# Softmax weights of the edge loop: exponentials also written to PSUM, message multiply reads them there

A Trainium2 kernel in raw Bass, reviewed for correctness before it was run.

## The reference

~~~python
import numpy as np
import jax
import jax.numpy as jnp
def _softmax(x, axis=-1):
    return jax.nn.softmax(x, axis=axis)
def _gelu(x):
    return jax.nn.gelu(x, approximate=True)
def _silu(x):
    return jax.nn.silu(x)
def _sigmoid(x):
    return jax.nn.sigmoid(x)
def _layernorm(x, axis=-1, eps=1e-05):
    m = jnp.mean(x, axis=axis, keepdims=True)
    v = jnp.var(x, axis=axis, keepdims=True)
    return (x - m) / jnp.sqrt(v + eps)
def _scatter_add(tgt, idx, src, axis=0):
    return tgt.at[idx].add(src)
def _segment_sum(src, seg, n):
    return jax.ops.segment_sum(src, seg, n)
kernel_name = 'mk_gnn_resnorm_d1_gnn_r8_8547be'
def setup_inputs(seed: int=0):
    np.random.seed(seed)
    _w = jnp.asarray
    def _rec_inputs():
        import jax
        import jax.numpy as jnp
        _gk = jax.random.key(seed)
        x = -0.0001006 + 1 * jax.random.normal(jax.random.fold_in(_gk, 1), (12500, 96), jnp.float32)
        _s = jax.random.randint(jax.random.fold_in(_gk, 2), (200000,), 0, 12500, jnp.int32)
        _d = jax.random.randint(jax.random.fold_in(_gk, 3), (200000,), 0, 12500, jnp.int32)
        _loop = jnp.arange(12500, dtype=jnp.int32)
        src = jnp.concatenate([_s, _d, _loop])
        dst = jnp.concatenate([_d, _s, _loop])
        _o = jnp.argsort(dst, stable=True)
        src = src[_o]
        dst = dst[_o]
        edge_attr_96 = 5.93493e-05 + 1.00006 * jax.random.normal(jax.random.fold_in(_gk, 11), (412500, 96), jnp.float32)
        return (x, src, dst, edge_attr_96)
    x, src, dst, edge_attr_96 = _rec_inputs()
    def _L0_gnn_setup():
        import jax, jax.numpy as jnp
        import numpy as np
        N_NODES = 6250
        N_EDGES = 100000
        IN_DIM = 96
        NUM_HEADS = 8
        HEAD_DIM = IN_DIM // NUM_HEADS
        key = jax.random.key(seed)
        ks = jax.random.split(key, 11)
        s = 1.0 / np.sqrt(IN_DIM)
        return {'x': jax.random.normal(ks[0], (N_NODES, IN_DIM), dtype=jnp.float32), 'edge_index': jax.random.randint(ks[1], (2, N_EDGES), 0, N_NODES, dtype=jnp.int64), 'edge_attr': jax.random.normal(ks[2], (N_EDGES, IN_DIM), dtype=jnp.float32), 'Wq': jax.random.normal(ks[3], (IN_DIM, IN_DIM), dtype=jnp.float32) * s, 'bq': jax.random.normal(ks[4], (IN_DIM,), dtype=jnp.float32) * s, 'Wk': jax.random.normal(ks[5], (IN_DIM, IN_DIM), dtype=jnp.float32) * s, 'bk': jax.random.normal(ks[6], (IN_DIM,), dtype=jnp.float32) * s, 'We': jax.random.normal(ks[7], (IN_DIM, IN_DIM), dtype=jnp.float32) * s, 'be': jax.random.normal(ks[8], (IN_DIM,), dtype=jnp.float32) * s, 'Wv': jax.random.normal(ks[9], (IN_DIM, IN_DIM), dtype=jnp.float32) * s, 'bv': jax.random.normal(ks[10], (IN_DIM,), dtype=jnp.float32) * s}
    _L0_gnn_all = _L0_gnn_setup()
    _L0_gnn_in = {k: v for k, v in _L0_gnn_all.items() if k in ('Wq', 'bq', 'Wk', 'bk', 'We', 'be', 'Wv', 'bv')}
    del _L0_gnn_all
    return {'x': x, 'src': src, 'dst': dst, 'edge_attr_96': edge_attr_96, 'L0_gnn_Wq': _L0_gnn_in['Wq'], 'L0_gnn_bq': _L0_gnn_in['bq'], 'L0_gnn_Wk': _L0_gnn_in['Wk'], 'L0_gnn_bk': _L0_gnn_in['bk'], 'L0_gnn_We': _L0_gnn_in['We'], 'L0_gnn_be': _L0_gnn_in['be'], 'L0_gnn_Wv': _L0_gnn_in['Wv'], 'L0_gnn_bv': _L0_gnn_in['bv']}
def reference(x, src, dst, edge_attr_96, L0_gnn_Wq, L0_gnn_bq, L0_gnn_Wk, L0_gnn_bk, L0_gnn_We, L0_gnn_be, L0_gnn_Wv, L0_gnn_bv):
    import jax
    import jax.numpy as jnp
    def _L0_gnn_ref(x, edge_index, edge_attr, Wq, bq, Wk, bk, We, be, Wv, bv):
        import jax, jax.numpy as jnp
        import numpy as np
        N_NODES = 6250
        N_EDGES = 100000
        IN_DIM = 96
        NUM_HEADS = 8
        HEAD_DIM = IN_DIM // NUM_HEADS
        N = x.shape[0]
        H, D = (NUM_HEADS, HEAD_DIM)
        Q_h = (x @ Wq + bq).reshape(N, H, D)
        K_h = (x @ Wk + bk).reshape(N, H, D)
        V_h = (x @ Wv + bv).reshape(N, H, D)
        E = (edge_attr @ We + be).reshape(-1, H, D)
        src_idx = edge_index[0]
        dst_idx = edge_index[1]
        src = K_h[src_idx]
        dest = Q_h[dst_idx]
        score = src * dest / jnp.sqrt(jnp.asarray(D, x.dtype))
        score = score * E
        score = jnp.exp(jnp.clip(score.sum(-1, keepdims=True), -5.0, 5.0))
        msg = V_h[src_idx] * score
        wV = jax.ops.segment_sum(msg, dst_idx, num_segments=N)
        Z = jax.ops.segment_sum(score, dst_idx, num_segments=N)
        h_out = wV / (Z + 1e-06)
        return h_out.reshape(N, H * D)
    edge_index = jnp.stack([src, dst])
    x = _layernorm(x + _L0_gnn_ref(x, edge_index, edge_attr_96, L0_gnn_Wq, L0_gnn_bq, L0_gnn_Wk, L0_gnn_bk, L0_gnn_We, L0_gnn_be, L0_gnn_Wv, L0_gnn_bv), axis=-1)
    return x
_drawn_inputs = setup_inputs
def setup_inputs(seed=0):
    import zlib
    import numpy as np
    out = dict(_drawn_inputs(seed))
    spreads = {}
    factors = {}
    for name, (base, spread) in spreads.items():
        noise = np.random.default_rng([zlib.crc32(name.encode()), seed]).standard_normal(out[name].shape)
        drawn = base * np.exp(spread * noise) if base else spread * noise
        out[name] = jnp.asarray(drawn.astype(out[name].dtype))
    for name, factor in factors.items():
        out[name] = (out[name] * factor).astype(out[name].dtype)
    return out
~~~

## The kernel before

This version passed the check below.

Parts that the change does not touch are left out, as marked.

~~~python
from contextlib import ExitStack
import concourse.bass as bass
from concourse import mybir
ALU = mybir.AluOpType
ACT = mybir.ActivationFunctionType
AX_X = mybir.AxisListType.X
F32 = mybir.dt.float32
BF16 = mybir.dt.bfloat16
I32 = mybir.dt.int32
I16 = mybir.dt.int16
P = 128
HEADS = 8
G = 4
CHUNK = P * G
WIN = 32
WIN_SHIFT = 5
PARTS = 3
SUM_LAG = 5
DEPTH = 4
MSG_RING = 8
OUT_RING = 8
TURN_DST = 9
SQ = 32
SEL = WIN * PARTS
SEL_READ = 106
SEL_LOAD = 102
RING = 8
HALF = RING // 2
EA_RING = 16
EA_GROUP = 4
EA_AHEAD = 16
IDX_RING = 16
IDX_GROUP = 4
IDX_AHEAD = 8
FREE_ROUNDS = 4
NP = 125
NP16 = 112
BATCH = 4
NOWHERE = -1.0e6
def at_least(engine, sem, value):
    if not (isinstance(value, int) and value <= 0):
        engine.wait_ge(sem, value)
def run_steps(engine, step, chunks, lag, round_values=None, lead=0, unroll=RING, ahead=0):
# ... lines 44 to 47 left out
        values = [None] * unroll if round_values is None else round_values(i)
        for u in range(unroll):
            step(i * unroll + u, u, values[u])
    for s in range(rounds * unroll, chunks + lag):
        step(s, s % unroll, None)
def run_batches(engine, step, batches, lag, shift=0, unroll=4):
    rounds = (batches - 1 - shift) // unroll
    for b in range(unroll + shift):
        step(b, b % unroll)
    with engine.Fori(1, rounds) as i:
        for u in range(unroll):
            step(i * unroll + u + shift, (u + shift) % unroll)
    for b in range(rounds * unroll + shift, batches + lag):
        step(b, b % unroll)
def gnn_kernel(nc, x, src, dst, edge_attr, Wq, bq, Wk, bk, We, be, Wv, bv, out):
    N, D = x.shape
    E = src.shape[0]
    HD = D // HEADS
    DA = D + 1
    DZ = D + HEADS
    C = (E + CHUNK - 1) // CHUNK
    FULL = E // CHUNK
    DUP = C * CHUNK - E
    NQ = 115
    NJ = FULL // NQ
    TILES = N // NP
    N_PAD = (N + WIN + P - 1) // P * P
    QSCALE = float(HD) ** -0.5
    EPS_LN = 1e-5
    assert NQ * NJ == FULL and FULL == C - 1 and NP * TILES == N
    BATCHES = TILES // BATCH
    assert TILES % BATCH == 0 and BATCHES % 4 == 1 and 1 << WIN_SHIFT == WIN
    assert N_PAD < 1 << 15 and SEL <= P
    assert G * D + WIN <= 512 and D % SQ == 0 and P % SQ == 0 and BATCH * max(DZ, NP) <= 512 and NQ * G <= 512 and BATCH % 2 == 0
    kv_dram = nc.dram_tensor("kv_table", (N, 2 * D), F32)
    q_dram = nc.dram_tensor("q_table", (N_PAD * PARTS, D), BF16)
    dst16_dram = nc.dram_tensor("dst_by_chunk", (C * CHUNK,), I16)
    base_dram = nc.dram_tensor("chunk_base", (C,), I32)
    extra_dram = nc.dram_tensor("chunk_extra_windows", (C,), I32)
    with ExitStack() as ctx:
        def sb(name, shape, dt=F32):
            return ctx.enter_context(nc.sbuf_tensor(name, shape, dt))
        def sem(name):
            return ctx.enter_context(nc.semaphore(name))
        iota_i = sb("iota_i", [P, P], I32)
        part_i = sb("part_i", [P, 1], I32)
        iota = sb("iota", [P, P])
        part = sb("part", [P, 1])
        sel_row_i = sb("sel_row_i", [P, 1], I32)
        sel_row = sb("sel_row", [P, 1])
        ident = sb("ident", [P, P])
        w_kvq = sb("w_kvq", [DA, 3 * D])
        w_e = sb("w_e", [DA, D])
        kv_mem = sb("kv_mem", [P, RING * G * 2 * D])
        kv = kv_mem[:, :].rearrange("p (c g d) -> p c g d", g=G, d=2 * D)
        x_in = kv_mem[:, 0:4 * BATCH * D].rearrange("p (u j d) -> p u j d", j=BATCH, d=D)
        kv_out = kv_mem[:, 4 * BATCH * D:12 * BATCH * D].rearrange("p (u j d) -> p u j d", j=BATCH, d=2 * D)
        ea_mem = sb("ea_mem", [P, EA_RING * CHUNK])
        ea = ea_mem[0:D, :].rearrange("p (c e) -> p c e", e=CHUNK)
        src_nat = ea_mem[0:NQ, 0:NJ * CHUNK]
        dst16 = ea_mem[0:NQ, NJ * CHUNK:NJ * CHUNK * 3 // 2].bitcast(I16)
        q_out = ea_mem[:, NJ * CHUNK * 3 // 2:NJ * CHUNK * 3 // 2 + 2 * BATCH * PARTS * D].bitcast(BF16).rearrange(
            "p (u j k d) -> p u j k d", j=BATCH, k=PARTS, d=D)
        msg_mem = sb("msg_mem", [P, MSG_RING * G * DZ])
        msg = msg_mem[:, :].rearrange("p (c g f) -> p c g f", g=G, f=DZ)
        q_rest = msg_mem[:, 0:2 * BATCH * D].rearrange("p (u j d) -> p u j d", j=BATCH, d=D)
        zero = sb("zero", [P, 1])
# ... lines 115 to 117 left out
        spare = sb("spare", [P, NJ * CHUNK])
        dst_nat = spare[0:NQ, 0:NJ * CHUNK]
        dst_end_row = kv_mem[0:1, 12 * BATCH * D:12 * BATCH * D + CHUNK].bitcast(I32)
        dst16_end = kv_mem[0:1, 12 * BATCH * D + CHUNK:12 * BATCH * D + CHUNK * 3 // 2].bitcast(I16)
# ... lines 122 to 127 left out
        base_tab = sb("base_tab", [1, C], I32)
        extra_tab = sb("extra_tab", [1, C], I32)
        most = sb("most", [1, 1], I32)
        base_all = sb("base_all", [P, C], I32)
        minus_id = sb("minus_id", [SEL, C])
        rel = sb("rel", [P, C * G])
        src_tab = sb("src_tab", [P, C * G])
        dst_b = sb("dst_b", [SEL_LOAD, RING, CHUNK], I16)
        q_win = sb("q_win", [SEL_READ, RING, D], BF16)
        src_idx = sb("src_idx", [P, IDX_RING, G], I32)
        eaT = sb("eaT", [DA, DEPTH, CHUNK])
        away = sb("away", [SEL, 2, CHUNK], BF16)
        ohT = sb("ohT", [SEL, MSG_RING, CHUNK], BF16)
        oh = sb("oh", [P, DEPTH, G, WIN])
        kqe = sb("kqe", [P, G, D])
        raw_score = sb("raw_score", [P, G * HEADS])
        score = sb("score", [P, 2, G * HEADS])
        f_node_id = sb("f_node_id", [SEL, 1])
        f_ohT = away[:, 0, :]
        f_rel = sb("f_rel", [P, G])
        f_oh = oh[:, 0, :, :]
        x_res = spare[:, 0:4 * BATCH * D].rearrange("p (u j d) -> p u j d", j=BATCH, d=D)
        y = kv_mem[:, 0:OUT_RING * BATCH * D].rearrange("p (u j d) -> p u j d", j=BATCH, d=D)
        z_inv = sb("z_inv", [P, 2, BATCH, HEADS])
        y_stats = sb("y_stats", [P, 2, BATCH, 6])
        mean_var = sb("mean_var", [P, 2, BATCH, 2])
        eps = sb("eps", [P, 1])
        std = sb("std", [P, 2, BATCH])
        std_inv = sb("std_inv", [P, 2, BATCH])
        shift = sb("shift", [P, 2, BATCH])
        bank = [ctx.enter_context(nc.psum_tensor(f"bank{i}", [P, 512], F32)) for i in range(8)]
        e_ps = [bank[i][:, 0:G * D] for i in range(DEPTH)]
        sum_ps = [bank[i][0:DZ, G * D:G * D + WIN] for i in range(DEPTH)]
        q_ps = bank[DEPTH:2 * DEPTH]
        iota_made = sem("iota_made")
        ident_step = sem("ident_step")
        ident_ready = sem("ident_ready")
        ones_ready = sem("ones_ready")
        zero_set = sem("zero_set")
        w_kvq_in = sem("w_kvq_in")
        w_e_in = sem("w_e_in")
        dst_in = sem("dst_in")
        src_in = sem("src_in")
        src_end_in = sem("src_end_in")
        src_float = sem("src_float")
        src_turned = sem("src_turned")
        src_made = sem("src_made")
        ends_in = sem("ends_in")
        pad_zeroed = sem("pad_zeroed")
        x_in_landed = [sem(f"x_in_landed{i}") for i in range(4)]
        x_turned = sem("x_turned")
        x_copied = sem("x_copied")
        kv_done = sem("kv_done")
        kv_evac = sem("kv_evac")
        kv_stored = [sem(f"kv_stored{i}") for i in range(4)]
        w_q_scaled = sem("w_q_scaled")
        q_done = sem("q_done")
        q_first = sem("q_first")
        q_first_off = sem("q_first_off")
        q_second = sem("q_second")
        q_parts_ready = sem("q_parts_ready")
        pad_stored = sem("pad_stored")
        q_stored = [sem(f"q_stored{i}") for i in range(4)]
        range_step = sem("range_step")
        range_ready = sem("range_ready")
        range_stored = sem("range_stored")
        dst_float = sem("dst_float")
# ... lines 195 to 215 left out
        score_ready = sem("score_ready")
        exp_done = sem("exp_done")
        msg_ready = sem("msg_ready")
        acc_added = sem("acc_added")
        f_ea_in = sem("f_ea_in")
# ... lines 221 to 260 left out
        NODE_PARTS = [(0, NP16), (NP16, NP)]
# ... lines 262 to 271 left out
        IN_TAB = "these tables hold a chunk's least destination and how many further windows it has"
# ... lines 273 to 299 left out
        def load_edges(engine, s, g):
# ... lines 301 to 303 left out
            for edge, slot, chunks in parts:
                for k in range(0, D, SQ):
                    engine.dma_start(ea[k:k + SQ, slot:slot + chunks, :].rearrange("i c (b f) -> i (c b) f", f=SQ),
                                     edge_attr[bass.ds(edge, chunks * CHUNK), k:k + SQ].rearrange(
                                         "(b i) f -> i b f", i=SQ)).then_inc(ea_in[g], 16)
        def landed_edges(engine, c, u):
            if isinstance(c, int):
                last = c // EA_GROUP == (C - 1) // EA_GROUP
                engine.wait_ge(ea_in[u // EA_GROUP], 16 * (D // SQ) * (c // EA_RING + (2 if last else 1)))
            else:
                engine.wait_ge(ea_in[u // EA_GROUP], (c - u) * (16 * (D // SQ) // EA_RING) + 16 * (D // SQ))
        def load_destinations(engine, s, h):
            count = min(HALF, C - s) if isinstance(s, int) else HALF
            engine.dma_start(dst_b[:, h * HALF:h * HALF + count, :], dst16_dram[bass.ds(s * CHUNK, count * CHUNK)].rearrange(
                "(a c r) -> a c r", a=1, c=count).to_broadcast((SEL_LOAD, count, CHUNK))).then_inc(dst_b_in[h], 16)
        def load_queries(engine, u, base):
            engine.dma_start(q_win[:, u, :], q_dram[bass.ds(base * PARTS, SEL_READ), :]).then_inc(q_win_in[u], 16)
# ... lines 321 to 325 left out
        def _(sp):
            def node_batch(b, u):
# ... lines 328 to 330 left out
                if not isinstance(b, int) or b >= 3:
                    m, um = b - 3, (u - 3) % 4
                    sp.wait_ge(kv_evac, (m + 1) * 2)
                    for lo, hi in NODE_PARTS:
                        sp.dma_start(kv_t[lo:hi, bass.ds(m * BATCH, BATCH), :], kv_out[lo:hi, um, :, :]).then_inc(kv_stored[um], 16)
            for b in range(4):
                load_x(sp, b, b)
# ... lines 338 to 364 left out
            def further(c, extra):
                base = sp.value_load(base_tab[0:1, bass.ds(c, 1)], min_val=0, max_val=N - 1)
                first_edge = first_edge_of(c)
                for k in range(0, D, SQ):
                    sp.dma_start(ea[k:k + SQ, 0, :].rearrange("i (b f) -> i b f", f=SQ),
                                 edge_attr[bass.ds(first_edge, CHUNK), k:k + SQ].rearrange("(b i) f -> i b f", i=SQ)).then_inc(f_ea_in, 16)
                sp.dma_start(dst_b[0:SEL, 0, :], dst16_dram[bass.ds(c * CHUNK, CHUNK)].rearrange(
                    "(a r) -> a r", a=1).to_broadcast((SEL, CHUNK))).then_inc(f_dst_in, 16)
                sp.dma_start(q_win[0:SEL, 0, :], q_dram[bass.ds(base * PARTS, SEL), :]).then_inc(f_q_win_in, 16)
                with sp.Fori(0, extra) as j:
# ... lines 375 to 399 left out
        def _(pool):
# ... lines 401 to 432 left out
            pool.wait_ge(dst16_made, 2)
            pool.dma_start(dst16_dram[0:FULL * CHUNK].rearrange("(q r) -> q r", q=NQ), dst16).then_inc(dst16_stored, 16)
            pool.dma_start(dst16_dram[FULL * CHUNK:C * CHUNK].rearrange("(a r) -> a r", a=1), dst16_end).then_inc(dst16_stored, 16)
            pool.wait_ge(src_in, 32)
            nc.gpsimd.tensor_copy(src_nat, src_nat.bitcast(I32)).then_inc(src_float, 1)
            pool.wait_ge(range_ready, 1)
            pool.dma_start(base_dram[0:FULL].rearrange("(q j) -> q j", j=NJ), lohi_i[0:NQ, 0, :]).then_inc(range_stored, 16)
            pool.dma_start(extra_dram[0:FULL].rearrange("(q j) -> q j", j=NJ), lohi_i[0:NQ, 3, :]).then_inc(range_stored, 16)
            pool.dma_start(base_dram[FULL:C].rearrange("(a r) -> a r", a=1), lohi_end_i[:, 0:1]).then_inc(range_stored, 16)
            pool.dma_start(extra_dram[FULL:C].rearrange("(a r) -> a r", a=1), lohi_end_i[:, 3:4]).then_inc(range_stored, 16)
            pool.wait_ge(range_stored, 64)
            pool.dma_start(base_tab[:, :], base_dram.rearrange("(a c) -> a c", a=1)).then_inc(tabs_in, 16)
            pool.dma_start(extra_tab[:, :], extra_dram.rearrange("(a c) -> a c", a=1)).then_inc(tabs_in, 16)
            pool.dma_start(base_all[:, :], base_dram.rearrange("(a c) -> a c", a=1).to_broadcast((P, C))).then_inc(tabs_in, 16)
            wait_all(pool, kv_stored)
            def step(s, u, paced):
# ... lines 449 to 479 left out
            def finish(b, u):
# ... lines 481 to 484 left out
                if not isinstance(b, int) or b >= 2:
# ... lines 486 to 489 left out
                    pool.wait_ge(mean_negated, b - 1)
                    nc.gpsimd.tensor_tensor(shift[0:NP, w, :], shift[0:NP, w, :], std_inv[0:NP, w, :], ALU.mult).then_inc(coef_ready, 1)
            run_batches(pool, finish, BATCHES, 2, 0, OUT_RING)
        @block.tensor
        def _(pe):
# ... lines 495 to 550 left out
            def step(s, u, _):
# ... lines 552 to 565 left out
                else:
                    pe.wait_ge(msg_ready, n + 1)
                if summing:
                    for g in range(G):
# ... lines 570 to 573 left out
            def further(c, extra):
# ... lines 575 to 590 left out
                with pe.Fori(0, extra) as j:
                    taken(pe, f_oh_built)
                    for g in range(G):
                        last = nc.tensor.matmul(sum_ps[1], msg[:, 0, g, :], oh[:, 0, g, :],
                                                start=(g == 0), stop=(g == G - 1))
                    last.then_inc(f_sums_ready, 1)
# ... lines 597 to 601 left out
            further_pass(pe, further)
            acc_cols = accT[0:DZ, 0:N].rearrange("f (p t) -> f t p", t=TILES)
            def turn_back(b, u):
                h = u % 2
                at_least(pe, y_attended, b - 1)
                for j in range(BATCH):
                    last = nc.tensor.transpose(bank[h][0:NP, j * DZ:(j + 1) * DZ], acc_cols[:, b * BATCH + j, :], ident[0:DZ, 0:DZ])
                last.then_inc(acc_turned, 1)
            for b in range(BATCHES):
                turn_back(b, b % 4)
        @block.scalar
        def _(act):
# ... lines 614 to 617 left out
            def node_batch(b, u):
                h = u % 2
                if not isinstance(b, int) or b < BATCHES:
                    act.wait_ge(x_turned, b + 1)
                    nc.scalar.copy(xT[0:D, bass.ds(b * (BATCH * NP), BATCH * NP)], bank[h][0:D, 0:BATCH * NP]).then_inc(x_copied, 1)
                if not isinstance(b, int) or b >= 1:
                    m, um = b - 1, (u - 1) % 4
                    if not isinstance(b, int) or m >= 4:
                        wait_batch(act, kv_stored, m - 4, um)
                    for k in range(2):
                        act.wait_ge(kv_done, m * 2 + k + 1)
                        nc.scalar.copy(kv_out[0:NP, um, 2 * k:2 * k + 2, :],
                                       bank[2 + 2 * (1 - h) + k][0:NP, 0:4 * D].rearrange("p (j d) -> p j d", d=2 * D)).then_inc(kv_evac, 1)
            run_batches(act, node_batch, BATCHES, 1, 1)
            def copy_sources(s, u):
                count = max(0, min(IDX_GROUP, C - s)) if isinstance(s, int) else IDX_GROUP
                if count > 0:
                    nc.scalar.copy(src_idx[:, u:u + count, :], src_tab[:, bass.ds(s * G, count * G)].rearrange(
                        "p (c g) -> p c g", g=G)).then_inc(src_copied, count)
            act.wait_ge(src_made, NJ + 1)
            for s in range(0, IDX_AHEAD, IDX_GROUP):
                copy_sources(s, s)
            def query_batch(b, u):
                if not isinstance(b, int) or b < BATCHES:
                    act.wait_ge(q_done, b + 1)
                    if not isinstance(b, int) or b >= 4:
                        wait_batch(act, q_stored, b - 4, u)
                    nc.scalar.copy(q_out[0:NP, u, :, 0, :], bank[2 + u][0:NP, 0:BATCH * D].rearrange(
                        "p (j d) -> p j d", d=D)).then_inc(q_first, 1)
                    if u % 2 == 1:
                        nc.scalar.copy(accT[:, bass.ds(b * (BATCH * NP), BATCH * NP)],
                                       zero[:, 0:1].to_broadcast((P, BATCH * NP))).then_inc(acc_zeroed, 1)
                if not isinstance(b, int) or b >= 1:
                    act.wait_ge(q_first_off, b)
                    nc.scalar.copy(q_out[0:NP, (u - 1) % 4, :, 1, :], q_rest[0:NP, (u - 1) % 2, :, :]).then_inc(q_second, 1)
            act.wait_ge(zero_set, 1)
            run_batches(act, query_batch, BATCHES, 1, 1)
            act.wait_ge(node_id_ready, 1)
            def step(s, u, base):
                m, t, w, r = s - 1, s + DEPTH, (u + DEPTH) % RING, s + RING - 1
                if not isinstance(s, int) or 0 <= m < C:
                    act.wait_ge(score_ready, m + 1)
                    nc.scalar.activation(msg[:, (u - 1) % MSG_RING, :, D:DZ],
                                         score[:, (u - 1) % 2, :].rearrange("p (g h) -> p g h", g=G), ACT.Exp).then_inc(exp_done, 1)
                if not isinstance(s, int) or t < C:
                    if w % HALF == 0:
                        landed_half(act, t, w)
                    nc.scalar.activation(away[:, u % 2, :], dst_b[0:SEL, w, :], ACT.Abs,
                                         bias=minus_id[:, bass.ds(t, 1)]).then_inc(away_done, 1)
                    if not isinstance(s, int) or m >= 0 and r < C:
                        if base is None:
                            base = act.value_load(base_tab[0:1, bass.ds(r, 1)], min_val=0, max_val=N - 1)
                        load_queries(act, (u - 1) % RING, base)
                    act.wait_ge(away_done, t + 1)
                    nc.scalar.activation(ohT[:, w, :], away[:, u % 2, :], ACT.Relu, bias=1.0, scale=-1.0).then_inc(ohT_built, 1)
                    if w % HALF == HALF - 1 and (not isinstance(t, int) or t + HALF + 1 < C):
                        load_destinations(act, t + HALF + 1, w // HALF)
                if u % IDX_GROUP == 0 and (not isinstance(s, int) or s >= 0):
                    copy_sources(s + IDX_AHEAD, (u + IDX_AHEAD) % IDX_RING)
                if u % EA_GROUP == EA_AHEAD % EA_GROUP and (not isinstance(s, int) or 0 <= s and s + EA_AHEAD < C):
                    if isinstance(s, int) and s == 0:
                        act.wait_ge(ea_turned, EA_GROUP)
                    load_edges(act, s + EA_AHEAD, (u + EA_AHEAD) % EA_RING // EA_GROUP)
            run_steps(act, step, C, 1, lambda i: [base for k in range(2) for base in load_bases(act, i * EA_RING + (k + 1) * RING - 1)],
                      lead=DEPTH, unroll=IDX_RING, ahead=EA_AHEAD + EA_GROUP)
            def further(c, extra):
                taken(act, f_score_ready)
                nc.scalar.activation(msg[:, 0, :, D:DZ], score[:, 0, :].rearrange("p (g h) -> p g h", g=G),
                                     ACT.Exp).then_inc(f_exp_done, 1)
                taken(act, f_chunk_done_act)
            def sources(c):
                nc.scalar.copy(src_idx[:, 0, :], src_tab[:, bass.ds(c * G, G)]).then_inc(f_src_in, 1)
                act.wait_ge(f_kv_in, (c + 1) * (16 * G))
            act.wait_ge(most_ready, 1)
            further_pass(act, further, sources)
            act.wait_ge(eps_set, 1)
            def output(b, u):
# ... lines 695 to 707 left out
        def _(dve):
# ... lines 709 to 715 left out
            nc.vector.tensor_copy(sel_row[:, :], sel_row_i[:, :]).then_inc(ident_step, 1)
            nc.vector.tensor_tensor(ident[:, :], iota[:, :], part[:, 0:1].to_broadcast((P, P)), ALU.is_equal).then_inc(ident_ready, 1)
            dve.wait_ge(w_kvq_in, 16 * 6)
            nc.vector.tensor_scalar(w_kvq[:, 2 * D:3 * D], w_kvq[:, 2 * D:3 * D], QSCALE, None, ALU.mult).then_inc(w_q_scaled, 1)
            rows = dst_nat.rearrange("q (j r) -> q j r", j=NJ)
            dve.wait_ge(dst_float, 1)
            nc.vector.tensor_reduce(lohi[0:NQ, 0, :], rows, AX_X, ALU.min).then_inc(range_step, 1)
            nc.vector.tensor_reduce(lohi[0:NQ, 1, :], rows, AX_X, ALU.max).then_inc(range_step, 1)
            dve.wait_ge(ends_in, 32)
            nc.vector.tensor_reduce(lohi_end[:, 0:1], dst_end_row, AX_X, ALU.min).then_inc(range_step, 1)
            nc.vector.tensor_reduce(lohi_end[:, 1:2], dst_end_row, AX_X, ALU.max).then_inc(range_step, 1)
            dve.wait_ge(range_step, 4)
            nc.vector.tensor_copy(lohi_i[0:NQ, 0, :], lohi[0:NQ, 0, :]).then_inc(range_step, 1)
            nc.vector.tensor_tensor(lohi_i[0:NQ, 2, :], lohi[0:NQ, 1, :], lohi[0:NQ, 0, :], ALU.subtract).then_inc(range_step, 1)
            nc.vector.tensor_copy(lohi_end_i[:, 0:1], lohi_end[:, 0:1]).then_inc(range_step, 1)
            nc.vector.tensor_tensor(lohi_end_i[:, 2:3], lohi_end[:, 1:2], lohi_end[:, 0:1], ALU.subtract).then_inc(range_step, 1)
            dve.wait_ge(range_step, 8)
            nc.vector.tensor_scalar(lohi_i[0:NQ, 3, :], lohi_i[0:NQ, 2, :], WIN_SHIFT, None, ALU.logical_shift_right).then_inc(range_step, 1)
            dve.wait_ge(range_step, 9)
            nc.vector.tensor_scalar(lohi_end_i[:, 3:4], lohi_end_i[:, 2:3], WIN_SHIFT, None, ALU.logical_shift_right).then_inc(range_ready, 1)
            rel_v, src_v = [tab[:, 0:FULL * G].rearrange("p (q j g) -> p q j g", j=NJ, g=G) for tab in (rel, src_tab)]
            for j in range(NJ):
                dve.wait_ge(dst_turned, j + 1)
                ps = bank[6][:, 0:G * NQ].rearrange("p (g q) -> p q g", g=G)
                nc.vector.tensor_copy(rel_v[:, :, j, :], ps).then_inc(rel_made, 1)
            nc.vector.tensor_copy(rel[:, FULL * G:C * G], dst_end[:, :]).then_inc(rel_made, 1)
            dve.wait_ge(src_end_in, 16)
            nc.vector.tensor_copy(src_tab[:, FULL * G:C * G], src_end[:, :]).then_inc(src_made, 1)
            for j in range(NJ):
                dve.wait_ge(src_turned, j + 1)
                ps = bank[7][:, 0:G * NQ].rearrange("p (g q) -> p q g", g=G)
                nc.vector.tensor_copy(src_v[:, :, j, :], ps).then_inc(src_made, 1)
            dve.wait_ge(tabs_in, 48)
            nc.vector.tensor_reduce(most[:, :], extra_tab[:, :], AX_X, ALU.max).then_inc(most_ready, 1)
            dve.wait_ge(most_ready, 1)
            dve.wait_ge(rel_made, NJ + 1)
            nc.vector.tensor_scalar(minus_id[:, :], base_all[0:SEL, :], sel_row[0:SEL, 0:1], -1.0,
                                    ALU.add, ALU.mult).then_inc(node_id_ready, 1)
            rel_cg = rel[:, :].rearrange("p (c g) -> p c g", g=G)
            nc.vector.tensor_tensor(rel_cg, rel_cg, base_all[:, :].unsqueeze(2).to_broadcast((P, C, G)),
                                    ALU.subtract).then_inc(node_id_ready, 1)
            dve.wait_ge(node_id_ready, 2)
# ... lines 758 to 761 left out
            def query_batch(b, u):
                if not isinstance(b, int) or b < BATCHES:
                    dve.wait_ge(q_first, b + 1)
                    at_least(dve, q_parts_ready, b - 1)
                    nc.vector.tensor_tensor(q_rest[0:NP, u % 2, :, :], bank[2 + u][0:NP, 0:BATCH * D].rearrange("p (j d) -> p j d", d=D),
                                            q_out[0:NP, u, :, 0, :], ALU.subtract).then_inc(q_first_off, 1)
                    if u % 2 == 0:
# ... lines 769 to 775 left out
            dve.wait_ge(acc_zeroed, 1 + BATCHES)
            def step(s, u, base):
                a, m, n, t = s, s - 1, s - SUM_LAG, s + DEPTH
                ua, um, v = u % RING, (u - 1) % RING, u % DEPTH
                scores = not isinstance(s, int) or 0 <= a < C
                messages = not isinstance(s, int) or 0 <= m < C
                sums = not isinstance(s, int) or n >= 0
                if not isinstance(s, int) or s >= 0:
                    dve.wait_ge(pe_step, a + 1)
                if messages:
                    nc.vector.tensor_tensor(oh[:, um % DEPTH, :, :], iota[:, 0:WIN].unsqueeze(1).to_broadcast((P, G, WIN)),
                                            rel[:, bass.ds(m * G, G)].unsqueeze(2).to_broadcast((P, G, WIN)),
                                            ALU.is_equal)
                if not isinstance(s, int) or 1 <= a <= C:
                    dve.wait_ge(score_ready, a)
                elif a > C:
                    dve.wait_ge(acc_added, n)
                if sums:
                    if base is None:
                        base = dve.value_load(base_tab[0:1, bass.ds(n, 1)], min_val=0, max_val=N - 1)
                    acc = accT[0:DZ, bass.ds(base, WIN)]
                    nc.vector.tensor_tensor(acc, sum_ps[v], acc, ALU.add).then_inc(acc_added, 1)
                if scores:
                    landed(dve, kv_in, a, ua, 16 * G)
                    nc.vector.tensor_tensor(kqe[:, :, :], kv[:, ua, :, 0:D],
                                            q_ps[v][:, 0:G * D].rearrange("p (g d) -> p g d", g=G), ALU.mult).then_inc(kq_done, 1)
                    dve.wait_ge(kq_done, a + 1)
                    nc.vector.tensor_tensor(kqe[:, :, :], kqe[:, :, :],
                                            e_ps[v].rearrange("p (g d) -> p g d", g=G), ALU.mult).then_inc(kqe_done, 1)
                if messages:
                    dve.wait_ge(exp_done, m + 1)
                    nc.vector.tensor_tensor(msg[:, um % MSG_RING, :, 0:D].rearrange("p g (h d) -> p g h d", d=HD),
                                            kv[:, um, :, D:2 * D].rearrange("p g (h d) -> p g h d", d=HD),
                                            msg[:, um % MSG_RING, :, D:DZ].unsqueeze(3).to_broadcast((P, G, HEADS, HD)),
                                            ALU.mult).then_inc(msg_ready, 1)
                if scores:
                    dve.wait_ge(kqe_done, a + 1)
                    nc.vector.tensor_reduce(raw_score[:, :], kqe[:, :, :].rearrange("p g (h d) -> p (g h) d", d=HD),
                                            AX_X, ALU.add).then_inc(heads_summed, 1)
                if not isinstance(s, int) or t < C:
                    w = (u + DEPTH) % EA_RING
                    if w % EA_GROUP == 0:
                        landed_edges(dve, t, w)
                    nc.vector.transpose(eaT[0:D, v, :], ea[:, w, :]).then_inc(ea_turned, 1)
                if scores:
                    dve.wait_ge(heads_summed, a + 1)
                    nc.vector.tensor_scalar(score[:, ua % 2, :], raw_score[:, :], -5.0, 5.0, ALU.max, ALU.min).then_inc(score_ready, 1)
            run_steps(dve, step, C, SUM_LAG, lambda i: [base for k in range(2) for base in load_bases(dve, i * EA_RING + k * RING - SUM_LAG)],
                      lead=DEPTH, unroll=EA_RING, ahead=DEPTH + EA_GROUP)
            def further(c, extra):
                base = dve.value_load(base_tab[0:1, bass.ds(c, 1)], min_val=0, max_val=N - 1)
                def find_queries():
                    taken(dve, f_id_set)
                    nc.vector.tensor_tensor(f_ohT, dst_b[0:SEL, 0, :], f_node_id[:, 0:1].to_broadcast((SEL, CHUNK)),
                                            ALU.is_equal).then_inc(f_ohT_built, 1)
                    taken(dve, f_q_added)
                nc.vector.tensor_scalar(f_node_id[:, :], minus_id[:, bass.ds(c, 1)], -1.0, None, ALU.mult).then_inc(f_id_set, 1)
                taken(dve, f_ea_in, 16 * (D // SQ))
                nc.vector.transpose(eaT[0:D, 0, :], ea[:, 0, :]).then_inc(f_turned, 1)
                taken(dve, f_dst_in, 16)
                find_queries()
                with dve.Fori(0, extra) as j:
                    dve.sem_inc(f_load_go, 1)
                    nc.vector.tensor_scalar(f_node_id[:, :], f_node_id[:, :], float(WIN), None, ALU.add).then_inc(f_id_set, 1)
                    find_queries()
                dve.wait_ge(f_kv_in, (c + 1) * (16 * G))
                nc.vector.tensor_tensor(kqe[:, :, :], kv[:, 0, :, 0:D],
                                        q_ps[0][:, 0:G * D].rearrange("p (g d) -> p g d", g=G), ALU.mult).then_inc(f_kq_done, 1)
                taken(dve, f_kq_done)
                taken(dve, f_e_ready)
                nc.vector.tensor_tensor(kqe[:, :, :], kqe[:, :, :],
                                        e_ps[0].rearrange("p (g d) -> p g d", g=G), ALU.mult).then_inc(f_kqe_done, 1)
                taken(dve, f_kqe_done)
                nc.vector.tensor_reduce(raw_score[:, :], kqe[:, :, :].rearrange("p g (h d) -> p (g h) d", d=HD),
                                        AX_X, ALU.add).then_inc(f_heads_summed, 1)
                taken(dve, f_heads_summed)
                nc.vector.tensor_scalar(score[:, 0, :], raw_score[:, :], -5.0, 5.0, ALU.max, ALU.min).then_inc(f_score_ready, 1)
                taken(dve, f_exp_done)
                nc.vector.tensor_tensor(msg[:, 0, :, 0:D].rearrange("p g (h d) -> p g h d", d=HD),
                                        kv[:, 0, :, D:2 * D].rearrange("p g (h d) -> p g h d", d=HD),
                                        msg[:, 0, :, D:DZ].unsqueeze(3).to_broadcast((P, G, HEADS, HD)),
                                        ALU.mult).then_inc(f_msg_ready, 1)
                nc.vector.tensor_copy(f_rel[:, :], rel[:, bass.ds(c * G, G)]).then_inc(f_rel_set, 1)
                taken(dve, f_rel_set)
                with dve.Fori(0, extra) as j:
                    nc.vector.tensor_scalar(f_rel[:, :], f_rel[:, :], float(-WIN), None, ALU.add).then_inc(f_rel_set, 1)
                    taken(dve, f_rel_set)
                    nc.vector.tensor_tensor(f_oh, iota[:, 0:WIN].unsqueeze(1).to_broadcast((P, G, WIN)),
                                            f_rel[:, :].unsqueeze(2).to_broadcast((P, G, WIN)),
                                            ALU.is_equal).then_inc(f_oh_built, 1)
                    taken(dve, f_sums_ready)
                    acc = accT[0:DZ, bass.ds(within(base + (j + 1) * WIN), WIN)]
                    nc.vector.tensor_tensor(acc, sum_ps[1], acc, ALU.add).then_inc(f_acc_added, 1)
            further_pass(dve, further)
            def output(b, u):
# ... lines 871 to 873 left out
                third = not isinstance(b, int) or b >= 2
                sums = bank[h][0:NP, 0:BATCH * DZ].rearrange("p (j f) -> p j f", f=DZ)
                zi, yb = z_inv[0:NP, h, :, :], y[0:NP, u, :, :]
                if first:
                    dve.wait_ge(acc_turned, b + 1)
                    nc.vector.tensor_scalar(zi, sums[:, :, D:DZ], 1e-6, None, ALU.add).then_inc(z_step, 1)
                if first:
                    dve.wait_ge(z_step, 2 * b + 1)
                    nc.vector.reciprocal(zi, zi).then_inc(z_step, 1)
                if first:
# ... lines 884 to 886 left out
                    nc.vector.tensor_tensor(yb.rearrange("p j (h d) -> p j h d", d=HD),
                                            sums[:, :, 0:D].rearrange("p j (h d) -> p j h d", d=HD),
                                            zi.unsqueeze(3).to_broadcast((NP, BATCH, HEADS, HD)), ALU.mult).then_inc(y_attended, 1)
                if second:
                    dve.wait_ge(res_added, b)
# ... lines 892 to 908 left out
_INS = ['x', 'src', 'dst', 'edge_attr_96', 'L0_gnn_Wq', 'L0_gnn_bq', 'L0_gnn_Wk', 'L0_gnn_bk',
        'L0_gnn_We', 'L0_gnn_be', 'L0_gnn_Wv', 'L0_gnn_bv']
def kernel(**inputs):
# ... lines 912 to 917 left out
    for name in _INS:
        a = _np.ascontiguousarray(inputs[name])
        arrays[f"in_{name}_dram"] = a
        args.append(nc.dram_tensor(f"in_{name}_dram", a.shape, _mybir.dt.from_np(a.dtype), kind="ExternalInput").ap())
    args.append(nc.dram_tensor("out_0_dram", inputs["x"].shape, _mybir.dt.float32, kind="ExternalOutput").ap())
# ... lines 923 to 926 left out
~~~

## The change

In the main edge loop the Vector engine scales each gathered V row by the exponential of its head's score. The change has the Scalar engine write those exponentials into 32 spare fp32 columns of PSUM banks 0 to 3 (`weight_ps`), signal `exp_done` at once, and then write the same values into the last eight columns of each `msg` group for the denominator sum. The message multiply then takes one operand from SBUF and one from PSUM. That puts the nearer write on the critical score, exp and message chain and avoids a second SBUF input for the multiply.

~~~diff
--- before.py
+++ after.py
@@ -77,9 +77,9 @@
     assert NQ * NJ == FULL and FULL == C - 1 and NP * TILES == N
     BATCHES = TILES // BATCH
     assert TILES % BATCH == 0 and BATCHES % 4 == 1 and 1 << WIN_SHIFT == WIN
     assert N_PAD < 1 << 15 and SEL <= P
-    assert G * D + WIN <= 512 and D % SQ == 0 and P % SQ == 0 and BATCH * max(DZ, NP) <= 512 and NQ * G <= 512 and BATCH % 2 == 0
+    assert G * D + WIN + G * HEADS <= 512 and D % SQ == 0 and P % SQ == 0 and BATCH * max(DZ, NP) <= 512 and NQ * G <= 512 and BATCH % 2 == 0
     kv_dram = nc.dram_tensor("kv_table", (N, 2 * D), F32)
     q_dram = nc.dram_tensor("q_table", (N_PAD * PARTS, D), BF16)
     dst16_dram = nc.dram_tensor("dst_by_chunk", (C * CHUNK,), I16)
     base_dram = nc.dram_tensor("chunk_base", (C,), I32)
@@ -157,8 +157,9 @@
         shift = sb("shift", [P, 2, BATCH])
         bank = [ctx.enter_context(nc.psum_tensor(f"bank{i}", [P, 512], F32)) for i in range(8)]
         e_ps = [bank[i][:, 0:G * D] for i in range(DEPTH)]
         sum_ps = [bank[i][0:DZ, G * D:G * D + WIN] for i in range(DEPTH)]
+        weight_ps = [bank[i][:, G * D + WIN:G * D + WIN + G * HEADS] for i in range(DEPTH)]
         q_ps = bank[DEPTH:2 * DEPTH]
         iota_made = sem("iota_made")
         ident_step = sem("ident_step")
         ident_ready = sem("ident_ready")
@@ -656,10 +657,11 @@
             def step(s, u, base):
                 m, t, w, r = s - 1, s + DEPTH, (u + DEPTH) % RING, s + RING - 1
                 if not isinstance(s, int) or 0 <= m < C:
                     act.wait_ge(score_ready, m + 1)
+                    nc.scalar.activation(weight_ps[(u - 1) % DEPTH], score[:, (u - 1) % 2, :], ACT.Exp).then_inc(exp_done, 1)
                     nc.scalar.activation(msg[:, (u - 1) % MSG_RING, :, D:DZ],
-                                         score[:, (u - 1) % 2, :].rearrange("p (g h) -> p g h", g=G), ACT.Exp).then_inc(exp_done, 1)
+                                         score[:, (u - 1) % 2, :].rearrange("p (g h) -> p g h", g=G), ACT.Exp)
                 if not isinstance(s, int) or t < C:
                     if w % HALF == 0:
                         landed_half(act, t, w)
                     nc.scalar.activation(away[:, u % 2, :], dst_b[0:SEL, w, :], ACT.Abs,
@@ -805,10 +807,10 @@
                 if messages:
                     dve.wait_ge(exp_done, m + 1)
                     nc.vector.tensor_tensor(msg[:, um % MSG_RING, :, 0:D].rearrange("p g (h d) -> p g h d", d=HD),
                                             kv[:, um, :, D:2 * D].rearrange("p g (h d) -> p g h d", d=HD),
-                                            msg[:, um % MSG_RING, :, D:DZ].unsqueeze(3).to_broadcast((P, G, HEADS, HD)),
-                                            ALU.mult).then_inc(msg_ready, 1)
+                                            weight_ps[um % DEPTH].rearrange("p (g h) -> p g h", g=G).unsqueeze(3).to_broadcast(
+                                                (P, G, HEADS, HD)), ALU.mult).then_inc(msg_ready, 1)
                 if scores:
                     dve.wait_ge(kqe_done, a + 1)
                     nc.vector.tensor_reduce(raw_score[:, :], kqe[:, :, :].rearrange("p g (h d) -> p (g h) d", d=HD),
                                             AX_X, ALU.add).then_inc(heads_summed, 1)
~~~

## The check

The check is the build for the chip, then a run in the instruction-level simulator with its race detector on. The run must end, and the outputs must be finite and agree with the reference within bounds. The ways it can end:

A. it passes
B. a data race: two accesses to the same memory (SBUF, PSUM or DRAM) that nothing orders, a PSUM bank conflict among them
C. a semaphore race: a wait that different increments can meet, or an increment or clear that is not ordered with a wait and can change what the wait sees
D. deadlock or hang: instructions wait on each other for ever, whether the build finds the cycle, the simulator stops, or the run times out
E. NaN or inf turns up in an output or on the way
F. wrong values: finite, but they differ from the reference by more than the check allows
G. a read of memory that was never written or still holds another tile's data, or an access out of bounds
H. the build refuses the kernel: no space, an operand or instruction that the hardware rules do not allow, or a check of the builder such as low-precision accumulation
I. the chip stops the program with an error

## The review, before the run

**PSUM bank sharing.** `weight_ps[i]` occupies columns 416 to 447 of `bank[i]`. `e_ps[i]` has columns 0 to 383 and `sum_ps[i]` has 384 to 415. The bytes are disjoint, but the bank and all four quadrants are shared.

Before the change, bank `s % 4` had a simple life. PE step s wrote E for chunk s and the sums of chunk s-5. DVE step s read both, and PE step s+4 then took the bank again. DVE step s finishes those reads before it issues the `ea_turned` transpose for chunk s+4, so the bank was free by then.

The new columns outlive that turn. For chunk m:
- DVE step m issues the transpose for chunk m+4 (`ea_turned`) and only afterwards `score_ready` m+1.
- ACT step m+1 waits for `score_ready` m+1 and writes bank `m % 4`.
- DVE step m+1 reads that bank in the message multiply.
- PE step m+4 writes E of chunk m+4 and sums of chunk m-1 into the same bank. Its inputs are `ea_turned` m+5, `ohT_built` m+5 (ACT step m) and the message of chunk m-1. All of these come before the ACT write and the DVE read.

The main-loop PE waits are not shown, but the diff does not touch them and the old dataflow needed nothing later. The tail is visible. With E = 412500, C = 806. PE step 806 (n = 801) has `pe.wait_ge(msg_ready, n + 1)`, so it waits for 802 and then writes `sum_ps` in bank 2. Chunk 802's exponentials also go to bank 2, and their message is only `msg_ready` 803. PE write against ACT write, and PE write against DVE read, are both unordered. The Trainium skill's PSUM page says that any two engines in one bank and quadrant collide even at disjoint columns, and that nothing arbitrates.

**`msg[..., D:DZ]`, ACT to PE.** The second activation carries no increment, and `exp_done` now sits on the instruction before it. DVE no longer reads these columns. The chain `exp_done`, `msg_ready`, sum matmul therefore no longer covers the write.

In the steady loop a later ACT increment covers it. `ohT_built` for chunk m+5 follows it in ACT step m+1, and PE step m+5 needs that increment before summing chunk m.

When `t < C` fails, from ACT step 802 on, no `ohT_built` follows. Chunks 801 to 805 are summed behind `pe.wait_ge(msg_ready, n + 1)` alone. For chunk 805 no further increment exists before PE reads the denominator columns. This is a byte-level read/write race even if bank sharing were tolerated. By duration the short ACT write would probably land before the multiply ends, so values would look right, but duration is not order.

**Checked and found safe.**
- `exp_done` still counts one per chunk, and DVE's `dve.wait_ge(exp_done, m + 1)` orders ACT's `weight_ps` write before the DVE read.
- `score[m % 2]`: the second ACT read precedes `exp_done` m+2 in ACT order. DVE step m+2 waits for that before rewriting the slot.
- `weight_ps` indices agree: `(u - 1) % DEPTH` on ACT and `um % DEPTH` on DVE both give m % 4.
- The ring of eight `msg` slots keeps its old reuse distance.
- `oh` also has no increment of its own, but `msg_ready` follows it on the same engine, so it stays covered.
- Operands: ACT writes fp32 to PSUM, and DVE has one PSUM tensor input. 384 + 32 + 32 = 448 fits the bank.
- A matmul's start flag clears written-bits, not data, so the weight values survive it.
- The `further` pass keeps its own single Exp and semaphores.
- No wait value changed and no new cycle appears. The numerics are the same Exp.

**Least trust.** `weight_ps` in banks that PE refills four steps later, with the unsignalled second Exp close behind.

A 8%, B 85%, C 1%, D 1%, E 1%, F 1%, G 1%, H 1%, I 1%.

Forecast: B.

## The result

The version failed with a data race.

~~~text
PsumBankConflict: PSUM bank conflict (core 0): Activation WRITE(bank0) and the earlier PE WRITE(bank0) both use PSUM bank 0, partitions 0-31, and nothing orders them: the earlier instruction is PE instruction #392 and engine Activation is only synchronized with PE instructions through #364. Two engines may not access one 2048-byte PSUM bank within the same 32-partition quadrant at the same time, reads included and whether or not their bytes overlap (here partitions 0-127 on PE and 0-127 on Activation): the bank is one single-ported RAM per partition and the hardware does not arbitrate. On trn2 the NEFF runs to completion and NRT reports TRAINIUM_NC_ERROR_TYPE_PSUM_COLLISION (NRT_EXEC_COMPLETED_WITH_ERR, code 1004), a colliding read can return corrupted data and a colliding Activation or DVE write is mostly dropped; measured for every pairing of a PE write, an Activation read or write and a DVE read or write in one block, clean across quadrants and across banks. Order the two with a semaphore wait, or put them on different banks. (neuron-cc's scheduler fences such pairs, in a pass concourse does not run; Tile serializes the accesses to each PSUM bank.)
Prior Instruction I-2327 :  PE Matmult out=[dt.float32@bank0_set+288:[[512, 128], [1, 96]]] in=[dt.float32@w_e_set:[[96, 97], [1, 96]], dt.float32@eaT_set+384:[[2048, 97], [1, 128]]] start_tensor_calc=True stop_tensor_calc=True tile_size=(128, 128) tile_position=(0, 0) 
Current Instruction I-3158 : ACT Activation wait:S[score_ready]>=1 out=[dt.float32@bank0_set+416:[[512, 128], [1, 32]]] in=[dt.float32@score_set:[[64, 128], [1, 32]], 0, 1, 0] func=ActivationFunctionType.Exp  update:S[exp_done]++1
~~~

## The repair

A later version passed the same check. Against the failing version:

~~~diff
--- before.py
+++ after.py
@@ -72,19 +72,19 @@
     NJ = FULL // NQ
     TILES = N // NP
     N_PAD = (N + WIN + P - 1) // P * P
     QSCALE = float(HD) ** -0.5
     EPS_LN = 1e-5
     assert NQ * NJ == FULL and FULL == C - 1 and NP * TILES == N
     BATCHES = TILES // BATCH
     assert TILES % BATCH == 0 and BATCHES % 4 == 1 and 1 << WIN_SHIFT == WIN
     assert N_PAD < 1 << 15 and SEL <= P
-    assert G * D + WIN + G * HEADS <= 512 and D % SQ == 0 and P % SQ == 0 and BATCH * max(DZ, NP) <= 512 and NQ * G <= 512 and BATCH % 2 == 0
+    assert G * D + WIN <= 512 and D % SQ == 0 and P % SQ == 0 and BATCH * max(DZ, NP) <= 512 and NQ * G <= 512 and BATCH % 2 == 0
     kv_dram = nc.dram_tensor("kv_table", (N, 2 * D), F32)
     q_dram = nc.dram_tensor("q_table", (N_PAD * PARTS, D), BF16)
     dst16_dram = nc.dram_tensor("dst_by_chunk", (C * CHUNK,), I16)
     base_dram = nc.dram_tensor("chunk_base", (C,), I32)
     extra_dram = nc.dram_tensor("chunk_extra_windows", (C,), I32)
     with ExitStack() as ctx:
         def sb(name, shape, dt=F32):
             return ctx.enter_context(nc.sbuf_tensor(name, shape, dt))
         def sem(name):
@@ -152,19 +152,18 @@
         y_stats = sb("y_stats", [P, 2, BATCH, 6])
         mean_var = sb("mean_var", [P, 2, BATCH, 2])
         eps = sb("eps", [P, 1])
         std = sb("std", [P, 2, BATCH])
         std_inv = sb("std_inv", [P, 2, BATCH])
         shift = sb("shift", [P, 2, BATCH])
         bank = [ctx.enter_context(nc.psum_tensor(f"bank{i}", [P, 512], F32)) for i in range(8)]
         e_ps = [bank[i][:, 0:G * D] for i in range(DEPTH)]
         sum_ps = [bank[i][0:DZ, G * D:G * D + WIN] for i in range(DEPTH)]
-        weight_ps = [bank[i][:, G * D + WIN:G * D + WIN + G * HEADS] for i in range(DEPTH)]
         q_ps = bank[DEPTH:2 * DEPTH]
         iota_made = sem("iota_made")
         ident_step = sem("ident_step")
         ident_ready = sem("ident_ready")
         ones_ready = sem("ones_ready")
         zero_set = sem("zero_set")
         w_kvq_in = sem("w_kvq_in")
         w_e_in = sem("w_e_in")
         dst_in = sem("dst_in")
@@ -652,21 +651,20 @@
                     act.wait_ge(q_first_off, b)
                     nc.scalar.copy(q_out[0:NP, (u - 1) % 4, :, 1, :], q_rest[0:NP, (u - 1) % 2, :, :]).then_inc(q_second, 1)
             act.wait_ge(zero_set, 1)
             run_batches(act, query_batch, BATCHES, 1, 1)
             act.wait_ge(node_id_ready, 1)
             def step(s, u, base):
                 m, t, w, r = s - 1, s + DEPTH, (u + DEPTH) % RING, s + RING - 1
                 if not isinstance(s, int) or 0 <= m < C:
                     act.wait_ge(score_ready, m + 1)
-                    nc.scalar.activation(weight_ps[(u - 1) % DEPTH], score[:, (u - 1) % 2, :], ACT.Exp).then_inc(exp_done, 1)
                     nc.scalar.activation(msg[:, (u - 1) % MSG_RING, :, D:DZ],
-                                         score[:, (u - 1) % 2, :].rearrange("p (g h) -> p g h", g=G), ACT.Exp)
+                                         score[:, (u - 1) % 2, :].rearrange("p (g h) -> p g h", g=G), ACT.Exp).then_inc(exp_done, 1)
                 if not isinstance(s, int) or t < C:
                     if w % HALF == 0:
                         landed_half(act, t, w)
                     nc.scalar.activation(away[:, u % 2, :], dst_b[0:SEL, w, :], ACT.Abs,
                                          bias=minus_id[:, bass.ds(t, 1)]).then_inc(away_done, 1)
                     if not isinstance(s, int) or m >= 0 and r < C:
                         if base is None:
                             base = act.value_load(base_tab[0:1, bass.ds(r, 1)], min_val=0, max_val=N - 1)
                         load_queries(act, (u - 1) % RING, base)
@@ -798,28 +796,28 @@
                     acc = accT[0:DZ, bass.ds(base, WIN)]
                     nc.vector.tensor_tensor(acc, sum_ps[v], acc, ALU.add).then_inc(acc_added, 1)
                 if scores:
                     landed(dve, kv_in, a, ua, 16 * G)
                     nc.vector.tensor_tensor(kqe[:, :, :], kv[:, ua, :, 0:D],
                                             q_ps[v][:, 0:G * D].rearrange("p (g d) -> p g d", g=G), ALU.mult).then_inc(kq_done, 1)
                     dve.wait_ge(kq_done, a + 1)
                     nc.vector.tensor_tensor(kqe[:, :, :], kqe[:, :, :],
                                             e_ps[v].rearrange("p (g d) -> p g d", g=G), ALU.mult).then_inc(kqe_done, 1)
+                if scores:
+                    dve.wait_ge(kqe_done, a + 1)
+                    nc.vector.tensor_reduce(raw_score[:, :], kqe[:, :, :].rearrange("p g (h d) -> p (g h) d", d=HD),
+                                            AX_X, ALU.add).then_inc(heads_summed, 1)
                 if messages:
                     dve.wait_ge(exp_done, m + 1)
                     nc.vector.tensor_tensor(msg[:, um % MSG_RING, :, 0:D].rearrange("p g (h d) -> p g h d", d=HD),
                                             kv[:, um, :, D:2 * D].rearrange("p g (h d) -> p g h d", d=HD),
-                                            weight_ps[um % DEPTH].rearrange("p (g h) -> p g h", g=G).unsqueeze(3).to_broadcast(
-                                                (P, G, HEADS, HD)), ALU.mult).then_inc(msg_ready, 1)
-                if scores:
-                    dve.wait_ge(kqe_done, a + 1)
-                    nc.vector.tensor_reduce(raw_score[:, :], kqe[:, :, :].rearrange("p g (h d) -> p (g h) d", d=HD),
-                                            AX_X, ALU.add).then_inc(heads_summed, 1)
+                                            msg[:, um % MSG_RING, :, D:DZ].unsqueeze(3).to_broadcast((P, G, HEADS, HD)),
+                                            ALU.mult).then_inc(msg_ready, 1)
                 if not isinstance(s, int) or t < C:
                     w = (u + DEPTH) % EA_RING
                     if w % EA_GROUP == 0:
                         landed_edges(dve, t, w)
                     nc.vector.transpose(eaT[0:D, v, :], ea[:, w, :]).then_inc(ea_turned, 1)
                 if scores:
                     dve.wait_ge(heads_summed, a + 1)
                     nc.vector.tensor_scalar(score[:, ua % 2, :], raw_score[:, :], -5.0, 5.0, ALU.max, ALU.min).then_inc(score_ready, 1)
             run_steps(dve, step, C, SUM_LAG, lambda i: [base for k in range(2) for base in load_bases(dve, i * EA_RING + k * RING - SUM_LAG)],
~~~

## Which parts matter

Each of these was run through the same check:

- the repair without its part at lines 81 to 81 (from `assert G * D + WIN + G * HEADS <= 512 and D % SQ == 0 and P % SQ == 0 `) of the failing version: passed the check
- the repair without its part at lines 161 to 161 (from `weight_ps = [bank[i][:, G * D + WIN:G * D + WIN + G * HEADS] for i in `) of the failing version: passed the check
- only the part of the repair at lines 661 to 663 (from `nc.scalar.activation(weight_ps[(u - 1) % DEPTH], score[:, (u - 1) % 2,`) of the failing version: read memory that it had not written, or went out of bounds ("RuntimeError: Attempt to read data for psum tensor bank0 (id: 1) accessed memory that's partially uninitialized")
- only the part of the repair at lines 807 to 807 (from `if messages:`) of the failing version: failed with a data race ("RaceCondition: Single-core race (core 0) / WRITE(raw_score) without proper synchronization with prior op WRITE(raw_score) which is DVE instruction #109, but this WRITE is only synchronized with DVE instructions through #108. / Prior Instruction I-4789 : DVE TensorReduce wait:S[kqe_done]>=1 out=[dt.float32@raw_score_set:[[32, 128], [1, 32]]] in=[dt.float32@kqe_set:[[384, 128], [12, 32], [1, 12]]] op=AluOpType.add axis=AxisListType.X  update:S[heads_summed]++1")
- only the part of the repair at lines 811 to 816 (from `weight_ps[um % DEPTH].rearrange("p (g h) -> p g h", g=G).unsqueeze(3).`) of the failing version: deadlocked ("DeadlockException: Deadlock detected! / simulate(): machine quiescent with 45 timeline(s) still parked — deadlock: /   core 0 I-2334: parked on DeviceAcquire { device: Engine { engine: PE, component: WAIT_STAGE }, role: OTHER, parts: DeviceParts { mask: 65535, mode: 0 } }")
- the repair without its part at lines 807 to 807 (from `if messages:`) of the failing version: deadlocked ("DeadlockException: Deadlock detected! / simulate(): machine quiescent with 44 timeline(s) still parked — deadlock: /   core 0 I-2334: parked on DeviceAcquire { device: Engine { engine: PE, component: WAIT_STAGE }, role: OTHER, parts: DeviceParts { mask: 65535, mode: 0 } }")

## Why

The fault is the placement of `weight_ps`. Its columns 416 to 447 lie in banks 0 to 3, and PE keeps reusing those banks for E (`e_ps`) and for the sums (`sum_ps`). The bytes do not overlap, but the bank and the partitions are the same.

The message can be traced as follows.

- The Activation instruction waits for `score_ready` ≥ 1 and writes bank 0 at +416. That is `weight_ps[0]` for chunk 0, in ACT step 1.
- The PE matmul writes bank 0 at +288 from `eaT_set+384`. That is the fourth group of E, from `eaT` slot 0, so its chunk is a multiple of 4.
- Chunk 0's E is ruled out. DVE step 0 waits `dve.wait_ge(pe_step, a + 1)` before it posts `score_ready`, so ACT is ordered after PE step 0. The next candidate is chunk 4.
- The numbers fit. From #364 to #392 is 28 instructions: three steps of eight matmuls (four E, four query), then the four E matmuls of step 4. The PE lines are left out, so eight per step is an inference.

PE step 4 can run that early because DVE step 0 issues `nc.vector.transpose(eaT[0:D, v, :], ea[:, w, :]).then_inc(ea_turned, 1)` for chunk 4 before `score_ready`. At that point DVE has finished with bank 0's E, and in the old kernel the bank was then free. The new write comes after `score_ready`, and nothing orders it against PE's refill. The DVE read of `weight_ps` in the message multiply is exposed in the same way; no run reports that pair.

Two edits in the repair remove the conflict. The first drops the ACT write to `weight_ps`. The second lets the multiply read `msg[:, um % MSG_RING, :, D:DZ]` again. After that, ACT writes no weights in banks 0 to 3 and DVE reads none there. This is a cure: the conflicting accesses are gone.

Both are needed. With only the ACT part restored, the multiply still reads `weight_ps`, into which nothing writes weights any more, and the run stops on partially uninitialized `bank0`. With only the multiply's operand restored, the ACT write would stay in the bank that PE refills; no run tries that edit by itself.

The ACT part also moves `exp_done` back onto the write of `msg[..., D:DZ]`. In the failing version that write carried no increment, so the last chunks' sum matmuls had no order after it. No run isolates this, because the simulator stopped at chunk 0.

Moving the `tensor_reduce` ahead of the message multiply has nothing to do with the fault. The version before the change had the reduce after the multiply and passed. The other partial runs fail because the move is cut in half:

- With only the insertion at line 807, the reduce runs twice. In step 0 the two writes of `raw_score` follow each other, and the one wait between them, on `kqe_done`, is already met and does not cover the first write, hence the race on `raw_score`.
- Without the insertion, the old reduce is deleted and nothing in the main loop posts `heads_summed`. In code order DVE step 0 does the products, then the `ea_turned` transpose, then reaches `dve.wait_ge(heads_summed, a + 1)`. The increment it waits for no longer exists, so `score_ready` never comes. The printed line shows a PE instruction parked, and the PE code is left out, so its exact wait is not shown.

Removing the `assert` term and the `weight_ps` definition does not matter: the repair passes without either part. The version before the change, which has neither the PSUM weights nor the moved reduce, also passed.

The evidence does not show whether `weight_ps` could be kept with an added PE wait (not run).

## On a chip

Yes, if the two accesses coincide: the Trainium skill's PSUM page reports, as measured on trn2, that a TensorE write and a ScalarE write in one bank and quadrant raise PSUM_COLLISION even at disjoint columns, with status 1004 and the ScalarE write mostly dropped, so messages could use whatever the bank held there instead of the new weights. Nothing shown tells how often PE's refill and the ACT write would overlap in time on a chip.

## The review in hindsight

The forecast was right and named the pair that the tool reported. The deciding step was following one bank past its old lifetime: `ea_turned` for chunk m+4 is issued before `score_ready` m+1, and of PE step m+4's inputs "All of these come before the ACT write and the DVE read." With m = 0 this is the tool's message, chunk 4's E against chunk 0's exponentials.

The worked example lay elsewhere than the report. The worked numbers were spent on the tail, around chunks 801 to 805, because the PE waits of the main loop were not printed. The conflict appears at the first chunk, and the printed DVE order together with `wait_ge(score_ready, m + 1)` allows the same working with m = 0, though it too rests on an inference about the PE waits that are not printed.

The second suspicion, the `msg` write without an increment, follows from the printed code. It was neither confirmed nor refuted, since the run ended earlier. The remark that this write "would probably land before the multiply ends" rested on no figures.

## What to carry to other kernels

When a value is put into spare columns of a PSUM bank, check the bank's whole lifetime: find the event that lets the other engine refill it and make sure the new writes and reads come before that event, and check that each is also ordered against the other engines' earlier accesses to the bank. Disjoint columns do not help, because the Trainium skill's PSUM page says conflicts go by bank and 32-partition quadrant. When an instruction is moved, apply its deletion and its insertion together: here one half alone gave a duplicate unordered write, and the other half a wait that nothing posts.
